# A change to a kernel

A Trainium2 kernel in raw Bass. Each change is traced through the code before it is run; then its result is given, and at the end why.

## The inputs

From the reference program:

~~~python
kernel_name = 'mk_decoder_preln_d1_seqx_r4_0f9587'
~~~

The reference program's inputs, by name, type and shape:

~~~text
x: float32 [4, 512, 512]
ctx_512: float32 [4, 512, 128]
L0_attn_wq_w: float32 [512, 512]
L0_attn_wq_b: float32 [512]
L0_attn_wk_w: float32 [512, 128]
L0_attn_wk_b: float32 [128]
L0_attn_wv_w: float32 [512, 128]
L0_attn_wv_b: float32 [128]
L0_attn_o_w: float32 [512, 512]
L0_attn_o_b: float32 [512]
L0_xattn_W: float32 [1, 256]
L0_xattn_b: float32 [1]
L0_ffn_gate_w: float32 [8, 512]
L0_ffn_w1: float32 [8, 512, 704]
L0_ffn_w2: float32 [8, 352, 512]
L0_ffn_sw1: float32 [352, 512]
L0_ffn_sw2: float32 [352, 512]
L0_ffn_sw3: float32 [512, 352]
~~~

## The kernel

This version passes the check below. Parts that the changes do not touch are left out, as marked.

~~~python
from contextlib import ExitStack
import concourse.bass as bass
from concourse import mybir
F32 = mybir.dt.float32
F16 = mybir.dt.float16
BF16 = mybir.dt.bfloat16
I32 = mybir.dt.int32
U32 = mybir.dt.uint32
ALU = mybir.AluOpType
ACT = mybir.ActivationFunctionType
AX = mybir.AxisListType
B, T, D = 4, 512, 512
P = 128
NT = T // P
KC = D // P
HEADS, KVH, DK = 16, 4, 32
REP = HEADS // KVH
CTX = 128
NE, FF = 8, 352
TOK = B * T
TT = TOK // P
RT = (2 * TOK + NE * (P - 1)) // P
# ... lines 23 to 27 left out
WSCALE = 256.0
# ... lines 29 to 34 left out
SLAB = 3
# ... lines 36 to 51 left out
    def __init__(self, eng, sem, base=0):
        self.eng, self.sem, self.base, self.n = eng, sem, base, 0
    def link(self, ins, carrier=None):
# ... lines 55 to 60 left out
def decoder_kernel(nc, x, ctx, wq, wk, wv, bqk, bv, wo, bo, wi, wj, b_x, gate, w1, w2, cosT, sinT,
                   out, h3d, xsd, x3d, disp, yd):
# ... lines 63 to 66 left out
    with ExitStack() as stack:
# ... lines 68 to 71 left out
        W = sb("W", [P, (NE + 1) * WN], F16)
        ident = sb("ident", [P, P], F32)
        stage = sb("stage", [P, W1N + W2N], F32)
        arena = sb("arena", [P, ARENA], F32)
        used = {"w": SLAB * WN // 2, "a": 0}
        Wf = W[:, :].bitcast(F32)
        def take(where, n):
            o = used[where]
            used[where] = o + n
            assert used[where] <= ((NE + 1) * WN // 2 if where == "w" else ARENA), (where, used)
            return (Wf if where == "w" else arena)[:, o:o + n]
# ... lines 83 to 88 stand in the diff
        xlo = xparts[:, KC * T // 2:].bitcast(F16).rearrange("p (k t) -> p k t", k=KC)
        oT_hi, oT_lo = xhi, xlo
        wqkv_hi = take16("w", KC * NQKV).rearrange("p (k n) -> p k n", k=KC)
        wqkv_lo = take16("w", KC * NQKV).rearrange("p (k n) -> p k n", k=KC)
        wo_hi = take16("w", KC * D).rearrange("p (k n) -> p k n", k=KC)
        wo_lo = take16("w", KC * D).rearrange("p (k n) -> p k n", k=KC)
        pT = take("w", 4 * 2 * T).rearrange("p (s h q) -> p s h q", s=4, h=2)
        cos_sb = take("w", T)
        sin_sb = take("w", T)
        th = take("w", NT * T).rearrange("p (t m) -> p t m", t=NT)
        wo_stage = th
        Qst = take16("w", HEADS * T).rearrange("p (h t) -> p h t", h=HEADS)
        qk_hi = take16("w", 5 * T).rearrange("p (c t) -> p c t", c=5)
        qk_lo = take16("w", 5 * T).rearrange("p (c t) -> p c t", c=5)
        ctx_sb = take("w", NT * CTX).rearrange("p (t d) -> p t d", t=NT)
        ctxT = take("w", T)
        bo_sb = take("w", D)
        bv_sb = take("w", P)
        wj_sb = take("w", P)
        V = take("w", NT * P).rearrange("p (t d) -> p t d", t=NT)
        ones32 = take("w", DK)
        mk = take("w", P // 2).bitcast(BF16)
        identb = take("w", P // 2).bitcast(BF16)
# ... lines 112 to 127 stand in the diff
        qb = take("a", 2 * T).rearrange("p (s t) -> p s t", s=2)
        t1 = take("a", 2 * T).rearrange("p (s t) -> p s t", s=2)
        sh = take("a", T)
        rot = take("a", T)
        recip = rot
        Vn = sh.rearrange("p (t d) -> p t d", t=NT)
        zero = take("a", D)
        nm_hi = take16("a", T)
        nm_lo = take16("a", T)
        ps = stack.enter_context(nc.psum_tensor("ps", [P, 8, 512], F32))
# ... lines 138 to 151 left out
        st_out = sem("st_out")
# ... lines 153 to 165 left out
        sj_ps = sem("sj_ps")
# ... lines 167 to 180 left out
        xrb_ok = sem("xrb_ok")
        op_ps = sem("op_ps")
        x2_ok = sem("x2_ok")
        x3_ok = sem("x3_ok")
        h3_ok = sem("h3_ok")
        whi_ok = sem("whi_ok")
        wlo_ok = sem("wlo_ok")
        row_in = [sem(f"row_in{i}") for i in range(B)]
# ... lines 189 to 199 left out
        blo_ok = sem("blo_ok")
# ... lines 201 to 209 left out
        lg_ok = sem("lg_ok")
        g_in = sem("g_in")
        g_ok = sem("g_ok")
        bconst = sem("bconst")
# ... lines 214 to 232 left out
        table_ok = sem("table_ok")
        ub = {"o": 0}
        def takeb(n):
            o = ub["o"]
            ub["o"] = o + n
# ... lines 238 to 279 stand in the diff
        ge = Wf[:, fb0 + 4 * D:fb0 + 8 * D].rearrange("p (s c d) -> p s c d", s=2, c=2)
        fin = stage[:, 4 * D:6 * D].rearrange("p (s d) -> p s d", s=2)
        xs = stage[:, 6 * D:8 * D].rearrange("p (s d) -> p s d", s=2)
        def static(v):
            return isinstance(v, int)
        def w_cols(off, o, n, rows_=P):
            return W[0:rows_, off + o:off + o + n] if static(off) else W[0:rows_, bass.ds(off + o, n)]
        def dram_rows(t_, base, n=P):
            return t_[base:base + n, :] if static(base) else t_[bass.ds(base, n), :]
        def pipeline(eng, base, n, step):
            loops = max(0, (n - 6) // 2) if n > ST else 0
            first = 4 if loops else 0
            for i in range(first):
                step(i, (i + base) % 2, i // 2)
            if loops:
                with eng.Fori(0, loops) as j:
                    step(j * 2 + 4, 0, j + 2)
                    step(j * 2 + 5, 1, j + 2)
            for i in range(first + 2 * loops, n + 2):
                step(i, (i + base) % 2, i // 2)
        def batches(eng, stage_fn):
            stage_fn(0)
            with eng.Fori(1, B - 2) as b:
                stage_fn(b)
            stage_fn(B - 2)
            stage_fn(B - 1)
# ... lines 306 to 312 stand in the diff
        def _(sp):
            def load_x(b):
                sp.wait_ge(xt_ok, b * NT)
                sp.dma_start(xb, dram_rows(x_rows, b * T, T).rearrange("(t p) d -> p t d", p=P)).then_inc(x_in, 16)
            def load_ctx(b):
                sp.wait_ge(ctxT_ps, b)
                sp.dma_start(ctx_sb, dram_rows(ctx_rows, b * T, T).rearrange("(t p) d -> p t d", p=P))\
# ... lines 320 to 337 left out
            def load_xr(b):
                sp.wait_ge(st_out, 16 * 2 * NT * b)
                sp.dma_start(xr, dram_rows(x_rows, b * T, T).rearrange("(t p) d -> p t d", p=P)).then_inc(xr_in, 16)
            def store_rows(b):
                for t in range(NT):
                    sp.wait_ge(x3_ok, NT * b + t + 1)
                    sp.dma_start(dram_rows(x3d, b * T + t * P), x2[:, t, :]).then_inc(st_out, 16)
                for t in range(NT):
                    sp.wait_ge(h3_ok, NT * b + t + 1)
                    sp.dma_start(dram_rows(h3d, b * T + t * P), xr[:, t, :]).then_inc(st_out, 16)
            load_x(0)
            for lo, n, src in ((0, D, wq), (D, P, wk), (D + P, P, wv)):
                sp.dma_start(wstage[:, :, lo:lo + n], src.rearrange("(k p) n -> p k n", p=P)).then_inc(wqkv_in, 16)
            for dst, src in ((bqk_sb[:, 0:5], bqk), (cos_sb, cosT), (sin_sb, sinT), (bv_sb, bv), (wj_sb, wj),
                             (wi_sb[:, 0:1], wi), (bx_sb[:, 0:1], b_x), (bo_sb, bo)):
# ... lines 353 to 358 left out
            with sp.Fori(0, RT) as i:
                sp.dma_start(disp[bass.ds(i * P, P), :], zero).then_inc(zeroed, 16)
            def batch(b):
                load_negmax(b)
                if has(b, 2):
                    load_x(b + 2)
                if has(b, -1):
                    store_rows(b - 1)
                load_xr(b)
                if has(b, 1):
# ... lines 369 to 381 stand in the diff
                src, src0 = (disp, 0) if mode == "routed" else (h3d, first * P)
                dst, dst0 = {"shared": (xsd, 0), "routed": (yd, 0), "final": (out_rows, first * P)}[mode]
                def load(i, slot):
                    if not (static(i) and i + fb < 2):
                        sp.wait_ge(bt_ps, i + (base - 1))
                    sp.dma_start(bx[:, slot, :], dram_rows(src, i * P + src0)).then_inc(b_in[slot], 16)
                def step(i, k, h):
                    if not static(i) or i + 2 < n:
                        load(i + 2, k)
                    if not static(i) or i >= 2:
                        sp.wait_ge(y_ok, i + (fb - 1))
                        sp.dma_start(dram_rows(dst, i * P + (dst0 - 2 * P)), yb[:, k, :]).then_inc(y_out[k], 16)
                        if mode == "final":
# ... lines 395 to 397 left out
                    if mode != "routed" and i < n:
                        sp.dma_start(x3b[:, i % 2, :], x3d[(first + i) * P:(first + i + 1) * P, :])\
                            .then_inc(x3_in[i % 2], 16)
                    if mode == "final" and i < n:
                        sp.dma_start(xs[:, i % 2, :], xsd[i * P:(i + 1) * P, :]).then_inc(xs_in[i % 2], 16)
                    if mode == "shared":
# ... lines 404 to 420 stand in the diff
            sp.wait_ge(sc_out[1], 32 * (TT - first_rows))
            tiles(TT + ST, RT, "routed")
            for k in range(2):
                sp.wait_ge(y_out[k], 16 * (ST // 2))
            tiles(TT + ST + RT, ST, "final")
            for k in range(2):
                sp.wait_ge(y_out[k], 16 * ((TT + RT + 1 - k) // 2))
                sp.wait_ge(fin_out[k], 16 * (ST // 2))
        @block.gpsimd
        def _(pool):
            pool.memset(ident[:, :], 0.0).then_inc(pz, 1)
# ... lines 432 to 435 left out
            pool.affine_select(out=ident[:, :], in_=ident[:, :], compare_op=ALU.not_equal, fill=1.0, base=0,
# ... lines 437 to 440 left out
            pool.tensor_copy(identb, ident[:, :]).then_inc(consts_ok, 1)
            def rope_cos(b):
                for k in range(5):
                    pool.wait_ge(qb_ok, 5 * b + k + 1)
                    pool.wait_ge(rope_ok, 5 * b + max(0, k - 1))
                    pool.tensor_tensor(t1[:, k % 2, :], qb[:, k % 2, :], cos_sb, ALU.mult).then_inc(t1_ok, 1)
            def add_bias(b):
                pool.wait_ge(xr_in, 16 * b + 16)
                for t in range(NT):
                    pool.tensor_tensor(xr[:, t, :], xr[:, t, :], bo_sb, ALU.add).then_inc(xrb_ok, 1)
# ... lines 451 to 456 left out
            def load_expert(s):
                for h in range(2):
                    if not (static(s) and s == 0):
                        pool.wait_ge(wlo_ok, s * 2 + (h - 1))
                    src = (w1, w2)[h]
                    src = src[s:s + 1] if static(s) else src[bass.ds(s, 1)]
# ... lines 463 to 478 left out
            pool.wait_ge(st_out, 16 * 2 * NT * B)
# ... lines 480 to 482 left out
            pool.affine_select(out=lt_b, in_=lt_b, compare_op=ALU.is_gt, fill=0.0, base=0,
                               pattern=[[1, P]], channel_multiplier=-1).then_inc(bconst, 1)
            for dst, pattern in ((iota8, [[0, TT], [1, NE]]), (it128, [[0, NE], [P, 16]]), (itile, [[1, RT], [0, NE]])):
                pool.iota(dst, pattern=pattern, base=0, channel_multiplier=0,
                          allow_small_or_imprecise_dtypes=True).then_inc(bconst, 1)
# ... lines 488 to 493 stand in the diff
            for k in range(2):
                pool.wait_ge(y_out[k], 16 * ((ST + RT + 1 - k) // 2))
            pool.wait_ge(dn_ps, ST + RT)
            for t in range(ST):
                if t >= 2:
                    pool.wait_ge(fin_ok, t - 1)
                    pool.wait_ge(y_ok, ST + RT + t - 1)
                for c in range(2):
                    pool.indirect_dma_start(gd[:, t % 2, c, :], None, yd[:, :],
                                            bass.IndirectOffsetOnAxis(ap=slot_i[:, c, ST + t:ST + t + 1], axis=0))\
                        .then_inc(gd_in[t % 2], 16)
                for c in range(2):
                    pool.indirect_dma_start(ge[:, t % 2, c, :], None, yd[:, :],
                                            bass.IndirectOffsetOnAxis(ap=slot_i[:, c, t:t + 1], axis=0))\
                        .then_inc(ge_in[t % 2], 16)
        @block.scalar
        def _(a):
            def project(b):
                a.wait_ge(proj_ok, 7 * b)
                for t in range(NT):
                    a.wait_ge(xt_ok, NT * b + t + 1)
                    a.activation(xhi[:, :, t * P:(t + 1) * P],
                                 ps[:, XT_BANK[t], :].rearrange("p (k t) -> p k t", k=KC), ACT.Copy).then_inc(xhi_ok, 1)
                if static(b) and b == 0:
                    a.wait_ge(par_in, 16 * NPAR)
                for k in range(5):
                    a.wait_ge(proj_ok, 7 * b + k + 1)
                    a.wait_ge(rope_ok, 5 * b + max(0, k - 1))
                    a.activation(qb[:, k % 2, :], ps[:, PROJ_BANK[k], :], ACT.Identity,
                                 bias=bqk_sb[:, CHUNK[k]:CHUNK[k] + 1], scale=1.0 / WSCALE).then_inc(qb_ok, 1)
            def context(b):
                a.wait_ge(ctxT_ps, b + 1)
                a.activation(ctxT, ps[:, 4, :], ACT.Copy).then_inc(ctxT_ok, 1)
                a.wait_ge(sj_ps, b + 1)
                a.wait_ge(sib_ok, b + 1)
                a.wait_ge(x3_ok, NT * b)
                if static(b) and b == 0:
                    a.wait_ge(wo_ok, 1)
                for t in range(NT):
                    a.activation(th[:, t, :], ps[:, 4, :], ACT.Tanh, bias=sib[:, t:t + 1], scale=0.5).then_inc(th_ok, 1)
# ... lines 534 to 549 left out
            def high_part(s, half):
                o, dst, n, _ = halves[half]
                if static(s) and s > SLAB:
                    a.wait_ge(stage_sp[half], (s - SLAB) * 16)
                    if s >= NE - 1:
                        a.wait_ge(sc_out[0], 32 * first_rows)
                    if s == NE:
                        a.wait_ge(sc_out[1], 32 * (TT - first_rows))
                else:
                    a.wait_ge(stage_in[half], s * 16 + 16)
                a.activation(w_cols(s * WN, dst, n), stage[:, o:o + n], ACT.Copy, scale=WSCALE).then_inc(whi_ok, 1)
            a.wait_ge(wqkv_in, 48)
            a.activation(wqkv_hi[:, :, 0:D], wstage[:, :, 0:D], ACT.Copy, scale=WSCALE)
            a.activation(wqkv_hi[:, :, D:NQKV], wstage[:, :, D:NQKV], ACT.Copy, scale=WSCALE).then_inc(wqkv_hi_ok, 1)
# ... lines 564 to 570 left out
            a.activation(wo_hi, wo_stage, ACT.Copy, scale=WSCALE).then_inc(wo_hi_ok, 1)
            def batch(b):
# ... lines 573 to 576 left out
                context(b)
                if has(b, 1):
                    copy_values(b + 1)
                    for half in range(2):
                        high_part(b, half)
            batches(a, batch)
            def router():
                def step(i, k):
                    a.wait_ge(bt_ps, i + 1)
                    if not static(i) or i >= 2:
                        a.wait_ge(lg_ps, i - 1)
                    a.activation(bhi[:, k, :, :], ps[:, 6 * k, :].rearrange("p (k t) -> p k t", k=KC), ACT.Copy)\
# ... lines 589 to 596 stand in the diff
            def tiles(base, n, mode):
                fb = base - TT
                def hi_part(i, k):
                    a.wait_ge(bt_ps, i + (base + 1))
                    if static(i) and i + fb < 2:
                        a.wait_ge(lg_ps, TT)
                    else:
                        a.wait_ge(up_ps, i + (fb - 1))
                    a.activation(bhi[:, k, :, :], ps[:, 0, :].rearrange("p (k t) -> p k t", k=KC), ACT.Copy)\
                        .then_inc(bhi_ok, 1)
                def step(i, k, h):
                    if not static(i) or i < n:
# ... lines 609 to 611 left out
                        a.activation(sil[:, k, :], ps[:, 1 + 2 * k, 0:FF], ACT.Silu, scale=1.0 / WSCALE)\
# ... lines 613 to 615 left out
                    if not static(i) or 1 <= i <= n:
                        a.wait_ge(at_ps, i + fb)
                        if not static(i) or i + fb >= 3:
                            a.wait_ge(dn_ps, i + (fb - 2))
                        a.activation(ahi[:, 1 - k, :, :], ps[:, 5, 0:3 * P].rearrange("p (k t) -> p k t", k=3), ACT.Copy)\
                            .then_inc(ahi_ok, 1)
                    if mode == "routed" and (not static(i) or i >= 2):
                        a.wait_ge(dn_ps, i + (fb - 1))
                        a.wait_ge(y_out[k], h * 16 + (fb // 2 - 1) * 16)
# ... lines 625 to 639 stand in the diff
        @block.vector
        def _(v):
            def newton(ch, mv_, nw_):
                var, half, tmp, y = (nw_[:, i, :] for i in range(4))
                ch.link(v.tensor_scalar(var, mv_[:, :, 1], EPS, None, ALU.add))
                ch.link(v.tensor_scalar(tmp.bitcast(I32), var.bitcast(I32), 1, None, ALU.arith_shift_right))
                ch.link(v.tensor_scalar(half, var, -0.5, None, ALU.mult))
                ch.link(v.tensor_scalar(y.bitcast(I32), tmp.bitcast(I32), -1, MAGIC, ALU.mult, ALU.add))
                for _ in range(3):
                    ch.link(v.tensor_tensor(tmp, y, y, ALU.mult))
                    ch.link(v.tensor_tensor(tmp, tmp, half, ALU.mult))
                    ch.link(v.scalar_tensor_tensor(out=y, in0=tmp, scalar=1.5, in1=y, op0=ALU.add, op1=ALU.mult))
# ... lines 652 to 660 left out
            def x_stats(b, ch):
                v.wait_ge(x_in, 16 * b + 16)
                norm_stats(ch, xb, stats, mv)
            def x_divide():
                for t in range(NT):
                    v.tensor_scalar(xb[:, t, :], xb[:, t, :], mv[:, t, 0:1], nw[:, 3, t:t + 1], ALU.subtract,
                                    ALU.mult).then_inc(xn_ok, 1)
# ... lines 668 to 699 left out
            def values(b):
                for half in range(2):
                    v.wait_ge(proj_ok, 7 * b + 6 + half)
# ... lines 703 to 707 left out
            def maxima(b):
# ... lines 709 to 717 left out
                v.scalar_tensor_tensor(out=nm_lo[0:HEADS, :], in0=ps[0:HEADS, 5, :], scalar=-1.0,
                                       in1=nm_hi[0:HEADS, :], op0=ALU.mult, op1=ALU.subtract).then_inc(nmlo_ok, 1)
            def normalise(b, c):
                v.wait_ge(pv_ok, PAIRS * b + (8 * c + 8))
                v.wait_ge(oTp_ok, KVH * b + c)
                rc0 = 2 * c + 1
                v.reciprocal(recip, ps[:, GROUP_BANK[c] + 1, :]).then_inc(rc_ok, 1)
                v.wait_ge(rc_ok, b * (2 * KVH) + rc0)
                v.tensor_tensor(recip, ps[:, GROUP_BANK[c], :], recip, ALU.mult).then_inc(oT_ok, 1)
                v.wait_ge(oT_ok, KVH * b + (c + 1))
                v.tensor_copy(oT_hi[:, c, :], recip).then_inc(rc_ok, 1)
                v.wait_ge(rc_ok, b * (2 * KVH) + (rc0 + 1))
                v.tensor_tensor(oT_lo[:, c, :], recip, oT_hi[:, c, :], ALU.subtract).then_inc(oTp_ok, 1)
            def context(b):
                v.wait_ge(si_ps, b + 1)
                v.wait_ge(th_ok, NT * b)
                v.tensor_scalar(sib, ps[:, 5, 0:NT], bx_sb[:, 0:1], 0.5, ALU.add, ALU.mult).then_inc(sib_ok, 1)
            def add_output(b, t):
                if t == 0:
                    v.wait_ge(st_out, 16 * 2 * NT * b)
                v.wait_ge(op_ps, NT * b + (t + 1))
                v.wait_ge(xrb_ok, NT * b + (t + 1))
                v.scalar_tensor_tensor(out=x2[:, t, :], in0=ps[:, OUT_BANK[t], :], scalar=1.0 / WSCALE,
                                       in1=xr[:, t, :], op0=ALU.mult, op1=ALU.add).then_inc(x2_ok, 1)
            def after_chain(b):
                return Chain(v, ch_op, b * N_AFTER)
            def x2_stats(b, ch):
                v.wait_ge(x2_ok, NT * b + NT)
                norm_stats(ch, x2, stats2, mv2)
                newton(ch, mv2, nw2)
                ch.link(v.tensor_tensor(lnB, mv2[:, :, 0], nw2[:, 3, :], ALU.mult))
                v.tensor_scalar(lnA, nw2[:, 3, :], 0.4, 1.0, ALU.mult, ALU.add)
                ch.link(v.tensor_scalar(lnB, lnB, -0.4, 0.3, ALU.mult, ALU.add))
            def form_x3(b, ch):
                v.wait_ge(th_ok, NT * b + NT)
                for t in range(NT):
                    ch.link(v.tensor_scalar(x2[:, t, :], x2[:, t, :], lnA[:, t:t + 1], lnB[:, t:t + 1], ALU.mult,
                                            ALU.add))
                    v.scalar_tensor_tensor(out=x2[:, t, :], in0=th[:, t, :], scalar=0.3, in1=x2[:, t, :],
                                           op0=ALU.mult, op1=ALU.add).then_inc(x3_ok, 1)
            def x3_stats(b, ch):
                v.wait_ge(x3_ok, NT * b + NT)
                norm_stats(ch, x2, stats2, mv2)
                newton(ch, mv2, nw2)
            def form_h3(b, ch):
                for t in range(NT):
                    v.tensor_scalar(xr[:, t, :], x2[:, t, :], mv2[:, t, 0:1], nw2[:, 3, t:t + 1], ALU.subtract,
                                    ALU.mult).then_inc(h3_ok, 1)
                assert ch.n == N_AFTER, ch.n
            def low_part(s, half):
                o, dst, n, _ = halves[half]
                v.wait_ge(whi_ok, s * 2 + (half + 1))
                v.scalar_tensor_tensor(out=w_cols(s * WN, dst + n, n), in0=stage[:, o:o + n], scalar=WSCALE,
                                       in1=w_cols(s * WN, dst, n), op0=ALU.mult, op1=ALU.subtract).then_inc(wlo_ok, 1)
# ... lines 772 to 775 left out
            v.scalar_tensor_tensor(out=wqkv_lo.rearrange("p k n -> p (k n)"), in0=stage[:, 0:KC * NQKV], scalar=WSCALE,
                                   in1=wqkv_hi.rearrange("p k n -> p (k n)"), op0=ALU.mult,
# ... lines 778 to 783 left out
            v.scalar_tensor_tensor(out=wo_lo, in0=wo_stage, scalar=WSCALE, in1=wo_hi, op0=ALU.mult,
                                   op1=ALU.subtract).then_inc(wo_ok, 1)
            def batch(b):
# ... lines 787 to 791 left out
                ch = after_chain(b - 1) if has(b, -1) else None
                if ch:
                    x2_stats(b - 1, ch)
                normalise(b, 0)
                if ch:
                    form_x3(b - 1, ch)
                normalise(b, 1)
                if ch:
# ... lines 800 to 810 stand in the diff
                if has(b, 1):
                    low_part(b, 0)
                add_output(b, 1)
                if has(b, 1):
                    low_part(b, 1)
                add_output(b, 2)
                if has(b, 2):
# ... lines 818 to 855 stand in the diff
                for t in range(TT):
                    ins = v.max(srt[:, t, :], LG[:, t, :])
                rch.link(ins)
                for t in range(TT):
                    ins = v.max_index(sidx[:, t, :], srt[:, t, :], LG[:, t, :])
                rch.link(ins)
                v.tensor_tensor(EX, srt, srt[:, :, 0:1].to_broadcast([P, TT, NE]), ALU.subtract).then_inc(diff_ok, 1)
                for c in range(2):
                    rch.link(v.tensor_copy(idx_f[:, c, :], sidx[:, :, c]))
                for c, one_hot in ((0, M1), (1, M2)):
                    rch.link(v.tensor_tensor(one_hot, iota8, idx_f[:, c, :].unsqueeze(2).to_broadcast([P, TT, NE]),
                                             ALU.is_equal))
                v.tensor_tensor(Mb, M1.rearrange("p t e -> p (t e)"), M2.rearrange("p t e -> p (t e)"), ALU.add)\
                    .then_inc(mb_ok, 1)
            def count_pairs():
                v.wait_ge(cnt_ps, 1)
                tot = ps[:, 7, TT * NE:2 * TT * NE].rearrange("p (t e) -> p t e", t=TT)
                rch.link(v.memset(pre[:, 0, :], 0.0))
                for t in range(1, TT):
                    rch.link(v.tensor_tensor(pre[:, t, :], tot[:, t - 1, :], pre[:, t - 1, :], ALU.add))
                rch.link(v.tensor_tensor(nte[:, 0, :], tot[:, TT - 1, :], pre[:, TT - 1, :], ALU.add))
                rch.link(v.tensor_tensor(cmp, it128, nte[:, 0, :].unsqueeze(2).to_broadcast([P, NE, 16]), ALU.is_lt))
                rch.link(v.tensor_reduce(nte[:, 1, :], cmp, AX.X, ALU.add))
# ... lines 879 to 881 left out
            def place_pairs():
# ... lines 883 to 885 left out
                v.tensor_scalar(toff[:, 0:RT], toff_f[:, 0:RT], float(WN), None, ALU.add).then_inc(table_ok, 1)
# ... lines 887 to 893 left out
                v.tensor_copy(slot_i, slot_f).then_inc(route_ok, 1)
# ... lines 895 to 905 left out
            def tiles(base, n, mode):
                fb = base - TT
                def lo_part(i, k):
                    v.wait_ge(bhi_ok, i + (base + 1))
                    v.tensor_tensor(blo[:, k, :, :], ps[:, 0, :].rearrange("p (k t) -> p k t", k=KC), bhi[:, k, :, :],
                                    ALU.subtract).then_inc(blo_ok, 1)
# ... lines 912 to 922 left out
                def step(i, k, h):
                    if not static(i) or i < n:
# ... lines 925 to 927 left out
                        v.scalar_tensor_tensor(out=act[:, k, :], in0=ps[:, 2 + 2 * k, 0:FF], scalar=1.0 / WSCALE,
                                               in1=sil[:, k, :], op0=ALU.mult, op1=ALU.mult).then_inc(act_ok, 1)
                    if not static(i) or i + 1 < n:
                        lo_part(i + 1, 1 - k)
                    if not static(i) or 1 <= i <= n:
                        v.wait_ge(ahi_ok, i + fb)
                        v.tensor_tensor(alo[:, 1 - k, :, :], ps[:, 5, 0:3 * P].rearrange("p (k t) -> p k t", k=3),
                                        ahi[:, 1 - k, :, :], ALU.subtract).then_inc(alo_ok, 1)
                    if mode == "final" and i >= 2:
# ... lines 937 to 946 left out
                        add_rows(x3b[:, s, :], gd, ST + i - 2, s).then_inc(x3g_ok, 1)
                        v.wait_ge(x3g_ok, i - 1)
                    if mode != "routed" and i >= 2:
                        s, seen = i % 2, i // 2
                        v.wait_ge(dn_ps, i + (fb - 1))
                        v.wait_ge(x3_in[s], 16 * seen + (16 * (ST // 2) if mode == "final" else 0))
                        if i + fb >= 4:
                            v.wait_ge(y_out[k], 16 * ((i - 2 + fb) // 2))
                        v.scalar_tensor_tensor(out=yb[:, k, :], in0=ps[:, 6, :], scalar=1.0 / WSCALE, in1=x3b[:, s, :],
                                               op0=ALU.mult, op1=ALU.add).then_inc(y_ok, 1)
                    if mode == "shared":
                        if i == 0:
                            place_pairs()
# ... lines 960 to 972 stand in the diff
        @block.tensor
        def _(pe):
            def project(b):
                for t in range(NT):
                    pe.wait_ge(xn_ok, NT * b + (t + 1))
                    if t < 2:
                        pe.wait_ge(v_ok, 2 * b)
                    for k in range(KC):
                        ins = pe.transpose(ps[:, XT_BANK[t], k * P:(k + 1) * P], xb[:, t, k * P:(k + 1) * P], ident[:, :])
# ... lines 982 to 987 left out
                for k, c in enumerate(CHUNK):
# ... lines 989 to 991 left out
                    for wpart, xpart in terms:
# ... lines 993 to 996 left out
                        for kc in range(KC):
                            ins = pe.matmul(ps[:, PROJ_BANK[k], :], wpart[:, kc, c * P:(c + 1) * P], xpart[:, kc, :],
                                            start=(n == 0), stop=(n == 3 * KC - 1))
                            n += 1
                    ins.then_inc(proj_ok, 1)
                for half in range(2):
                    pe.wait_ge(qb_ok, 5 * b + (4 + half))
# ... lines 1004 to 1011 left out
            def context(b):
                pe.wait_ge(ctx_ld, 16 * b + 16)
                pe.wait_ge(oT_ok, KVH * b + 3)
                for t in range(NT):
                    ins = pe.transpose(ps[:, 4, t * P:(t + 1) * P], ctx_sb[:, t, :], ident[:, :])
                ins.then_inc(ctxT_ps, 1)
                pe.wait_ge(ctxT_ok, b + 1)
                for t in range(NT):
                    ins = pe.matmul(ps[:, 5, t:t + 1], ctxT[:, t * P:(t + 1) * P], wi_sb[:, 0:1], start=True, stop=True)
                ins.then_inc(si_ps, 1)
                pe.matmul(ps[:, 4, :], wj_sb, ctxT, start=True, stop=True).then_inc(sj_ps, 1)
            def row_scores(b):
                pe.wait_ge(kst_in, 16 * 3 * KVH * b + 16 * 3 * KVH)
                pe.wait_ge(qst_in, 16 * 3 * REP * b + 16 * 3 * REP)
                for u in range(PAIRS):
# ... lines 1027 to 1029 left out
                    elif u == 2:
                        pe.wait_ge(x2_ok, NT * b)
# ... lines 1032 to 1043 left out
                pe.wait_ge(x2_ok, NT * b)
# ... lines 1045 to 1083 left out
            def output(b):
# ... lines 1085 to 1088 left out
                for t in range(NT):
                    if t >= 2:
                        pe.wait_ge(x2_ok, NT * b + (t - 1))
                    n = 0
                    for opart, wpart in ((oT_hi, wo_hi), (oT_hi, wo_lo), (oT_lo, wo_hi)):
                        for c in range(KC):
                            ins = pe.matmul(ps[:, OUT_BANK[t], :], opart[:, c, t * P:(t + 1) * P], wpart[:, c, :],
                                            start=(n == 0), stop=(n == 3 * KC - 1))
# ... lines 1097 to 1102 left out
            def batch(b):
                row_scores(b)
                if has(b, 1):
                    project(b + 1)
                attend(b)
                context(b)
                output(b)
# ... lines 1110 to 1120 stand in the diff
                    if i >= 2:
                        pe.wait_ge(lg_ok, i - 1)
                    n = 0
                    for left, g in ((bhi, g_hi), (bhi, g_lo), (blo, g_hi)):
                        for c in range(KC):
                            ins = pe.matmul(ps[:, 7 - 2 * k, 0:NE], left[:, k, c, :], g[:, c, :], start=(n == 0),
                                            stop=(n == 3 * KC - 1))
                            n += 1
                    ins.then_inc(lg_ps, 1)
                for i in range(TT + 1):
                    if i < TT:
                        transpose_rows(i, i % 2)
                    if i >= 1:
                        logits(i - 1, (i - 1) % 2)
            def tiles(base, n, mode):
                fb = base - TT
                def transpose_rows(i, k, h):
                    pe.wait_ge(b_in[k], 16 * ((i + fb) // 2 + 1) if static(i) else h * 16 + (fb // 2 + 1) * 16)
                    pe.wait_ge(blo_ok, i + base)
                    for c in range(KC):
                        ins = pe.transpose(ps[:, 0, c * P:(c + 1) * P], bx[:, k, c * P:(c + 1) * P], ident[:, :])
                    ins.then_inc(bt_ps, 1)
                def expert_of(i):
                    if mode != "routed":
                        return 0
                    at = toff[0:1, i:i + 1] if static(i) else toff[0:1, bass.ds(i, 1)]
# ... lines 1147 to 1161 left out
                def down(i, k):
# ... lines 1163 to 1166 left out
                    for left, part in ((ahi, 0), (ahi, 1), (alo, 0)):
                        for c, (_, r) in enumerate(FCH):
                            ins = pe.matmul(ps[:, 6, :], left[0:r, k, c, :],
                                            w_cols(off, 2 * W1N + part * W2N + c * D, D, r), start=(n == 0), stop=(n == 8))
                            n += 1
                    ins.then_inc(dn_ps, 1)
                def step(i, k, h):
# ... lines 1174 to 1177 left out
                    if not static(i) or 1 <= i <= n:
# ... lines 1179 to 1181 left out
                        for c, (o, r) in enumerate(FCH):
                            ins = pe.transpose(ps[0:r, 5, c * P:(c + 1) * P], act[:, 1 - k, o:o + r], ident[:, :])
                        ins.then_inc(at_ps, 1)
                    if not static(i) or i >= 2:
                        down(i - 2, k)
                transpose_rows(0, base % 2, 0)
                if mode == "shared":
                    pe.wait_ge(mb_ok, 1)
                    pe.wait_ge(lg_ok, TT)
# ... lines 1191 to 1196 stand in the diff
            tiles(TT, ST, "shared")
            pe.wait_ge(wlo_ok, 2 * (NE + 1))
            pe.wait_ge(table_ok, 1)
            pe.wait_ge(route_ok, 1)
            tiles(TT + ST, RT, "routed")
            tiles(TT + ST + RT, ST, "final")
def rope_tables():
    import numpy as np
    half = DK // 2
    inv = (1.0 / 10000.0 ** (np.arange(half, dtype=np.float32) / np.float32(half))).astype(np.float32)
    ang = np.arange(T, dtype=np.float32)[None, :] * inv[:, None]
# ... lines 1208 to 1210 left out
def kernel(**inputs):
# ... lines 1212 to 1219 left out
    w1 = np.concatenate([np.concatenate([g["L0_ffn_sw1"].T, g["L0_ffn_sw2"].T], axis=1)[None], g["L0_ffn_w1"]])
    w2 = np.concatenate([g["L0_ffn_sw3"].T[None], g["L0_ffn_w2"]])
    w2 = np.concatenate([w2, np.zeros((NE + 1, len(FCH) * P - FF, D), np.float32)], axis=1)
    ins = {
        "x": g["x"], "ctx": g["ctx_512"], "wq": g["L0_attn_wq_w"], "wk": g["L0_attn_wk_w"], "wv": g["L0_attn_wv_w"],
        "bqk": np.concatenate([g["L0_attn_wq_b"], g["L0_attn_wk_b"]]).reshape(5, P).T,
        "bv": np.broadcast_to(g["L0_attn_wv_b"], (P, P)),
        "wo": g["L0_attn_o_w"], "bo": np.broadcast_to(g["L0_attn_o_b"], (P, D)),
        "wi": W12[0, :CTX].reshape(CTX, 1), "wj": np.broadcast_to(W12[0, CTX:].reshape(CTX, 1), (CTX, P)),
# ... lines 1229 to 1242 left out
~~~

## The check

Each version is built for the chip and then run in the instruction-level simulator with its race detector on. The run must end, and the outputs must be finite and agree with the reference within bounds. A version can fail by a data race, a semaphore race, a deadlock, NaN or inf, wrong values, a read of memory that it has not written, or a refusal by the build. The simulator fills memory that was never written with NaN and refuses most reads of bytes that still belong to an earlier tile.

## Change 1, to the kernel above

~~~diff
--- before.py
+++ after.py
@@ -83,6 +83,16 @@
         def take16(where, n):
             return take(where, n // 2).bitcast(F16)
         wstage = stage[:, 0:KC * NQKV].rearrange("p (k n) -> p k n", k=KC)
+        stats = take("w", NT * 6).rearrange("p (t s) -> p t s", t=NT)
+        mv = take("w", NT * 2).rearrange("p (t s) -> p t s", t=NT)
+        stats2 = take("w", NT * 6).rearrange("p (t s) -> p t s", t=NT)
+        mv2 = take("w", NT * 2).rearrange("p (t s) -> p t s", t=NT)
+        nw = take("w", 16).rearrange("p (k t) -> p k t", k=4)
+        nw2 = take("w", 16).rearrange("p (k t) -> p k t", k=4)
+        sib = take("w", 4)
+        lnA = take("w", 4)
+        lnB = take("w", 4)
+        bx_sb = take("w", 2)
         xb = take("w", NT * D).rearrange("p (t d) -> p t d", t=NT)
         xparts = take("w", KC * T)
         xhi = xparts[:, 0:KC * T // 2].bitcast(F16).rearrange("p (k t) -> p k t", k=KC)
@@ -112,16 +122,6 @@
         m = take("w", NT * HEADS).rearrange("p (t h) -> p t h", t=NT)
         bqk_sb = take("w", 6)
         wi_sb = take("w", 2)
-        bx_sb = take("w", 2)
-        stats = take("w", NT * 6).rearrange("p (t s) -> p t s", t=NT)
-        mv = take("w", NT * 2).rearrange("p (t s) -> p t s", t=NT)
-        stats2 = take("w", NT * 6).rearrange("p (t s) -> p t s", t=NT)
-        mv2 = take("w", NT * 2).rearrange("p (t s) -> p t s", t=NT)
-        nw = take("w", 16).rearrange("p (k t) -> p k t", k=4)
-        nw2 = take("w", 16).rearrange("p (k t) -> p k t", k=4)
-        sib = take("w", 4)
-        lnA = take("w", 4)
-        lnB = take("w", 4)
         x2 = take("a", NT * D).rearrange("p (t d) -> p t d", t=NT)
         xr = take("a", NT * D).rearrange("p (t d) -> p t d", t=NT)
         Kst = take16("a", KVH * T).rearrange("p (c t) -> p c t", c=KVH)
@@ -238,42 +238,44 @@
             assert ub["o"] <= ARENA, ub["o"]
             return arena[:, o:o + n]
         bx = takeb(2 * D).rearrange("p (s d) -> p s d", s=2)
+        yb = takeb(2 * D).rearrange("p (s d) -> p s d", s=2)
+        x3b = takeb(2 * D).rearrange("p (s d) -> p s d", s=2)
+        cmp = takeb(NE * 16).rearrange("p (e k) -> p e k", e=NE)
+        pre = takeb(TT * NE).rearrange("p (t e) -> p t e", t=TT)
+        M1 = takeb(TT * NE).rearrange("p (t e) -> p t e", t=TT)
+        M2 = takeb(TT * NE).rearrange("p (t e) -> p t e", t=TT)
+        idx_f = takeb(2 * TT).rearrange("p (c t) -> p c t", c=2)
+        w12 = takeb(2 * TT).rearrange("p (c t) -> p c t", c=2)
+        slot_f = takeb(2 * TT).rearrange("p (c t) -> p c t", c=2)
+        slot_i = takeb(2 * TT).bitcast(I32).rearrange("p (c t) -> p c t", c=2)
+        zs = takeb(4 * TT).rearrange("p (c t) -> p c t", c=4)
+        Mb = takeb(TT * NE // 2).bitcast(BF16)
+        srt = takeb(TT * 8).rearrange("p (t e) -> p t e", t=TT)
+        assert ub["o"] <= 2 * NT * D
+        ub["o"] = 2 * NT * D
         bhi = takeb(D).bitcast(F16).rearrange("p (s k t) -> p s k t", s=2, k=KC)
         blo = takeb(D).bitcast(F16).rearrange("p (s k t) -> p s k t", s=2, k=KC)
-        sil = takeb(2 * FF).rearrange("p (s f) -> p s f", s=2)
-        act = takeb(2 * FF).rearrange("p (s f) -> p s f", s=2)
-        ahi = takeb(3 * P).bitcast(F16).rearrange("p (s k t) -> p s k t", s=2, k=3)
-        alo = takeb(3 * P).bitcast(F16).rearrange("p (s k t) -> p s k t", s=2, k=3)
-        yb = takeb(2 * D).rearrange("p (s d) -> p s d", s=2)
-        x3b = takeb(2 * D).rearrange("p (s d) -> p s d", s=2)
         lsr = takeb(3 * TT * NE)
         LG = lsr[:, 0:TT * NE].rearrange("p (t e) -> p t e", t=TT)
         sidx = lsr[:, TT * NE:2 * TT * NE].bitcast(U32).rearrange("p (t e) -> p t e", t=TT)
         R = lsr[:, 2 * TT * NE:].rearrange("p (t e) -> p t e", t=TT)
         cmt = lsr[:, 0:RT * NE].rearrange("p (i e) -> p i e", i=RT)
-        srt = takeb(TT * 8).rearrange("p (t e) -> p t e", t=TT)
         EX = takeb(TT * NE).rearrange("p (t e) -> p t e", t=TT)
-        M1 = takeb(TT * NE).rearrange("p (t e) -> p t e", t=TT)
-        M2 = takeb(TT * NE).rearrange("p (t e) -> p t e", t=TT)
-        pre = takeb(TT * NE).rearrange("p (t e) -> p t e", t=TT)
+        g_f = EX[:, 0:KC, :]
+        g_hi = takeb(KC * NE // 2).bitcast(F16).rearrange("p (k e) -> p k e", k=KC)
+        g_lo = takeb(KC * NE // 2).bitcast(F16).rearrange("p (k e) -> p k e", k=KC)
+        sil = takeb(2 * FF).rearrange("p (s f) -> p s f", s=2)
+        act = takeb(2 * FF).rearrange("p (s f) -> p s f", s=2)
+        ahi = takeb(3 * P).bitcast(F16).rearrange("p (s k t) -> p s k t", s=2, k=3)
+        alo = takeb(3 * P).bitcast(F16).rearrange("p (s k t) -> p s k t", s=2, k=3)
         iota8 = takeb(TT * NE).rearrange("p (t e) -> p t e", t=TT)
         it128 = takeb(NE * 16).rearrange("p (e k) -> p e k", e=NE)
-        cmp = takeb(NE * 16).rearrange("p (e k) -> p e k", e=NE)
         itile = takeb(RT * NE).rearrange("p (i e) -> p i e", i=RT)
-        Mb = takeb(TT * NE // 2).bitcast(BF16)
         lt_b = takeb(P // 2).bitcast(BF16)
         on_b = takeb(P // 2).bitcast(BF16)
-        idx_f = takeb(2 * TT).rearrange("p (c t) -> p c t", c=2)
-        w12 = takeb(2 * TT).rearrange("p (c t) -> p c t", c=2)
-        slot_f = takeb(2 * TT).rearrange("p (c t) -> p c t", c=2)
-        slot_i = takeb(2 * TT).bitcast(I32).rearrange("p (c t) -> p c t", c=2)
-        zs = takeb(4 * TT).rearrange("p (c t) -> p c t", c=4)
         nte = takeb(4 * NE).rearrange("p (c e) -> p c e", c=4)
         toff_f = takeb(RT + 1)
         toff = takeb(RT + 1).bitcast(I32)
-        g_hi = takeb(KC * NE // 2).bitcast(F16).rearrange("p (k e) -> p k e", k=KC)
-        g_lo = takeb(KC * NE // 2).bitcast(F16).rearrange("p (k e) -> p k e", k=KC)
-        g_f = EX[:, 0:KC, :]
         rows16 = Wf[:, (NE - 1) * WN // 2:(NE - 1) * WN // 2 + TT * D].rearrange("p (t d) -> p t d", t=TT)
         fb0 = WN // 2
         gd = Wf[:, fb0:fb0 + 4 * D].rearrange("p (s c d) -> p s c d", s=2, c=2)
@@ -306,7 +308,7 @@
         def has(b, ahead):
             return not static(b) or 0 <= b + ahead < B
         first_rows = -(-(WN // 2) // D)
-        units_at = ((), (0,), (1,), (2, 3), (4, 5), (6,), (7,), (8,), (9,), ())
+        units_at = ((), (0, 1), (2,), (3, 4), (5,), (6, 7), (8,), (9,), (10,), (11,))
         halves = ((0, 0, W1N, 2 * FF), (W1N, 2 * W1N, W2N, D))
         block = stack.enter_context(nc.Block())
         @block.sync
@@ -369,13 +371,18 @@
                     load_stacks(b + 1)
                     load_ctx(b + 1)
             batches(sp, batch)
+            sp.wait_ge(sj_ps, B)
+            sp.wait_ge(xrb_ok, NT * B)
+            sp.dma_start(g_f, gate.rearrange("(k p) e -> p k e", p=P)).then_inc(g_in, 16)
+            def load_rows(b):
+                sp.dma_start(rows16[:, b * NT:(b + 1) * NT, :],
+                             h3d[b * T:(b + 1) * T, :].rearrange("(t p) d -> p t d", p=P)).then_inc(row_in[b], 16)
+            for b in range(B - 1):
+                load_rows(b)
             store_rows(B - 1)
             sp.wait_ge(zeroed, 16 * RT)
             sp.wait_ge(st_out, 16 * 2 * NT * B)
-            sp.dma_start(g_f, gate.rearrange("(k p) e -> p k e", p=P)).then_inc(g_in, 16)
-            for b in range(B):
-                sp.dma_start(rows16[:, b * NT:(b + 1) * NT, :],
-                             h3d[b * T:(b + 1) * T, :].rearrange("(t p) d -> p t d", p=P)).then_inc(row_in[b], 16)
+            load_rows(B - 1)
             def tiles(base, n, mode):
                 fb = base - TT
                 first = 0 if mode == "shared" else ST
@@ -404,17 +411,14 @@
                         for u in units_at[i]:
                             load_half(2 + u)
                 def load_half(u):
-                    if u < 2 * (NE + 1 - SLAB) - 2:
-                        sp.wait_ge(wlo_ok, 2 * SLAB + u + 1)
-                        s, half = SLAB + 1 + u // 2, u % 2
+                    if u < 2 * (NE + 1 - SLAB):
+                        sp.wait_ge(wlo_ok, 2 * SLAB + u - 1)
+                        s, half = SLAB + u // 2, u % 2
                         o, _, cols, r = halves[half]
                         sp.dma_start(stage[:, o:o + cols].rearrange("p (k n) -> p k n", n=r),
                                      (w1, w2)[half][s].rearrange("(k p) n -> p k n", p=P)).then_inc(stage_sp[half], 16)
                 for i in range(2):
                     load(i, (i + base) % 2)
-                if mode == "shared":
-                    for u in range(2):
-                        load_half(u)
                 pipeline(sp, base, n, step)
             tiles(TT, ST, "shared")
             sp.wait_ge(sc_out[0], 32 * first_rows)
@@ -488,6 +492,8 @@
             pool.wait_ge(zeroed, 16 * RT)
             pool.wait_ge(route_ok, 1)
             for t in range(TT):
+                if t % NT == 0:
+                    pool.wait_ge(row_in[t // NT], 16)
                 for c in range(2):
                     pool.indirect_dma_start(disp[:, :], bass.IndirectOffsetOnAxis(ap=slot_i[:, c, t:t + 1], axis=0),
                                             rows16[:, t, :], None).then_inc(sc_out[int(t >= first_rows)], 16)
@@ -589,8 +595,6 @@
                         .then_inc(bhi_ok, 1)
                 step(0, 0)
                 step(1, 1)
-                for half in range(2):
-                    high_part(SLAB, half)
                 with a.Fori(1, TT // 2) as j:
                     step(j * 2, 0)
                     step(j * 2 + 1, 1)
@@ -625,15 +629,14 @@
                         a.activation(yb[:, k, :], ps[:, 6, :], ACT.Copy, scale=1.0 / WSCALE).then_inc(y_ok, 1)
                     if mode == "shared":
                         for u in units_at[i]:
-                            high_part(SLAB + 1 + u // 2, u % 2)
+                            high_part(SLAB + u // 2, u % 2)
                         if i == 2:
                             a.wait_ge(diff_ok, 1)
                             a.activation(EX, EX, ACT.Exp).then_inc(e_ok, 1)
                 hi_part(0, base % 2)
                 pipeline(a, base, n, step)
-            a.wait_ge(h3_ok, NT * B)
+            router()
             a.wait_ge(st_out, 16 * 2 * NT * B)
-            router()
             tiles(TT, ST, "shared")
             tiles(TT + ST, RT, "routed")
             tiles(TT + ST + RT, ST, "final")
@@ -800,11 +803,11 @@
                     x3_stats(b - 1, ch)
                     form_h3(b - 1, ch)
                 normalise(b, 2)
+                normalise(b, 3)
+                context(b)
                 if has(b, 2):
                     xch = x_chain(b + 2)
                     x_stats(b + 2, xch)
-                normalise(b, 3)
-                context(b)
                 if has(b, 2):
                     newton(xch, mv, nw)
                 add_output(b, 0)
@@ -818,38 +821,35 @@
                     x_divide()
                 add_output(b, 3)
             batches(v, batch)
-            ch = after_chain(B - 1)
-            x2_stats(B - 1, ch)
-            form_x3(B - 1, ch)
-            x3_stats(B - 1, ch)
-            form_h3(B - 1, ch)
-            v.wait_ge(st_out, 16 * 2 * NT * B)
             rch = Chain(v, r_dve)
             v.wait_ge(g_in, 16)
             rch.link(v.tensor_scalar(g_f, g_f, WSCALE, None, ALU.mult))
             v.memset(ps[96:P, 5, 2 * P:3 * P], 0.0).then_inc(g_ok, 1)
             rch.link(v.tensor_copy(g_hi, g_f))
             v.tensor_tensor(g_lo, g_f, g_hi, ALU.subtract).then_inc(g_ok, 1)
-            def router():
+            def route_tiles(first, last):
                 def lo_part(i, k):
                     v.wait_ge(bhi_ok, i + 1)
                     v.tensor_tensor(blo[:, k, :, :], ps[:, 6 * k, :].rearrange("p (k t) -> p k t", k=KC), bhi[:, k, :, :],
                                     ALU.subtract).then_inc(blo_ok, 1)
                 def take_logits(i, k):
                     v.wait_ge(lg_ps, i + 1)
-                    row = LG[:, i, :] if static(i) else LG[:, bass.ds(i, 1), :].rearrange("p o e -> p (o e)")
-                    v.tensor_scalar(row, ps[:, 7 - 2 * k, 0:NE], 1.0 / WSCALE, None, ALU.mult).then_inc(lg_ok, 1)
-                lo_part(0, 0)
-                lo_part(1, 1)
-                take_logits(0, 0)
-                for half in range(2):
-                    low_part(SLAB, half)
-                with v.Fori(1, TT // 2) as j:
-                    lo_part(j * 2, 0)
-                    take_logits(j * 2 - 1, 1)
-                    lo_part(j * 2 + 1, 1)
-                    take_logits(j * 2, 0)
-                take_logits(TT - 1, 1)
+                    v.tensor_scalar(LG[:, i, :], ps[:, 7 - 2 * k, 0:NE], 1.0 / WSCALE, None, ALU.mult).then_inc(lg_ok, 1)
+                for i in range(first, last):
+                    lo_part(i, i % 2)
+                    if i >= 1:
+                        take_logits(i - 1, (i - 1) % 2)
+                if last == TT:
+                    take_logits(TT - 1, 1)
+            ch = after_chain(B - 1)
+            route_tiles(0, NT)
+            x2_stats(B - 1, ch)
+            route_tiles(NT, 2 * NT)
+            form_x3(B - 1, ch)
+            route_tiles(2 * NT, 3 * NT)
+            x3_stats(B - 1, ch)
+            form_h3(B - 1, ch)
+            route_tiles(3 * NT, TT)
             def best_two():
                 v.wait_ge(bconst, 5)
                 v.wait_ge(lg_ok, TT)
@@ -960,13 +960,13 @@
                         if i == 2:
                             weigh_pairs()
                         for u in units_at[i]:
-                            low_part(SLAB + 1 + u // 2, u % 2)
+                            low_part(SLAB + u // 2, u % 2)
                 lo_part(0, base % 2)
                 if mode == "shared":
                     best_two()
                     count_pairs()
                 pipeline(v, base, n, step)
-            router()
+            v.wait_ge(st_out, 16 * 2 * NT * B)
             tiles(TT, ST, "shared")
             tiles(TT + ST, RT, "routed")
             tiles(TT + ST + RT, ST, "final")
@@ -1110,11 +1110,16 @@
             batches(pe, batch)
             def router():
                 def transpose_rows(i, k):
-                    pe.wait_ge(row_in[i // NT], 16)
+                    own = i >= (B - 1) * NT
+                    if own:
+                        pe.wait_ge(h3_ok, i + 1)
+                    else:
+                        pe.wait_ge(row_in[i // NT], 16)
                     if i >= 2:
                         pe.wait_ge(blo_ok, i - 1)
                     for c in range(KC):
-                        ins = pe.transpose(ps[:, 6 * k, c * P:(c + 1) * P], rows16[:, i, c * P:(c + 1) * P], ident[:, :])
+                        row = (xr[:, i % NT, :] if own else rows16[:, i, :])[:, c * P:(c + 1) * P]
+                        ins = pe.transpose(ps[:, 6 * k, c * P:(c + 1) * P], row, ident[:, :])
                     ins.then_inc(bt_ps, 1)
                 def logits(i, k):
                     pe.wait_ge(blo_ok, i + 1)
@@ -1191,6 +1196,7 @@
                     pe.matmul(ps[:, 7, 0:TT * NE], lt_b, Mb, start=True, stop=True)
                     pe.matmul(ps[:, 7, TT * NE:2 * TT * NE], on_b, Mb, start=True, stop=True).then_inc(cnt_ps, 1)
                 pipeline(pe, base, n, step)
+            pe.wait_ge(x2_ok, NT * B)
             pe.wait_ge(g_ok, 2)
             router()
             pe.wait_ge(wlo_ok, 2)
~~~

### Trace

1. The diff in order.
   - Small norm tiles (`stats` … `bx_sb`) move to the front of the "w" area.
   - The phase-two arena layout is reordered, with a jump to `2 * NT * D`.
   - `units_at` gets 12 units.
   - SP: `g_in` and `load_rows(0..2)` move ahead of `store_rows(B - 1)`. `load_half` is renumbered and its two leading calls go.
   - Pool: the scatter waits on `row_in`.
   - ACT: slab 3 moves from the router into shared tiles, and the router starts before the `st_out` wait.
   - DVE: `x_stats` moves after `context`. Routing is unrolled and interleaved with batch 3's norm, and the `st_out` wait moves later.
   - PE: rows 12 to 15 are transposed from `xr`. A wait on `x2_ok` is added.

2. The "w" offsets in floats. WN = 8704, so the area starts at 13056. The moved tiles take 110, to 13166. Then `xb` ends at 15214, `xparts` 17262, the four weight tiles 22382, `pT` 26478, cos/sin 27502, `th` 29550, `Qst` 33646, `qk_lo` 36206, `ctx_sb` 36718, `bo_sb` 37742, `V` 38510 and `wi_sb` 38742, under 39168. `rows16` is 30464 to 38656. The norm tiles formerly lay near its end; now they lie outside it.

3. Does the early `load_rows(0..2)`, 30464 to 36608, overwrite live data? It covers `Qst`, the qk tiles and part of `ctx_sb`. SP waits `sj_ps` 4, raised by PE's last context matmul, after row scores and the context transposes. `th` ends at 29550. Are the h3d rows of batch 2 stored? `load_xr(3)` waited `st_out` 16*2*4*3 = 384, all stores of batches 0 to 2, earlier on the same SP. Row block 3 loads after `st_out` 512. Both closed.

4. Do PE's rows 12 to 15 exist in time? `h3_ok` reaches 13 when `form_h3(3)` writes `xr` tile 0, and PE waits `i + 1` = 13 for i = 12. DVE reaches `form_h3` after `route_tiles(8, 12)`, whose last waits are `bhi_ok` 12 and `lg_ps` 11. PE gives logits 10 at trip 11, before it blocks on row 12. First trips: `lo_part(0)` needs `bhi_ok` 1, from ACT after `bt_ps` 1, needing `x2_ok` 16, already raised by `add_output`. No cycle.

5. Slab staging. Shared trip 1 runs units 0 and 1: slab 3, `stage_in` 64, as the else branch asks. `load_half(2)` waits `wlo_ok` 6 + 2 - 1 = 7, the low part of unit 0, then loads s = 4 with `stage_sp` 16. ACT's unit 2 at trip 2 waits (4-3)*16 = 16. The last is unit 11 at trip 9, s = 8, waiting 80 on `stage_sp[1]`; SP loads u = 2 to 11, five per half. The counts agree. SP's load of tile 2, in trip 0, precedes its `load_half(2)`, so DVE can reach the low parts.

6. Arena phase one: `x2` 0–2048, `xr` –4096, `Kst` –5120, `qb` –6144, `t1` –7168, `sh` –7680, `rot` –8192, `zero` 8192–8704, then `nm_hi` and `nm_lo`. RT = 5112 // 128 = 39. New phase two: `bx` –1024, `yb` –2048, `x3b` –3072, small routing tiles to 3968, jump to 4096, `bhi` –4608, `blo` –5120, `lsr` –5504, `EX` –5632, gates –5664, `sil` –6368, `act` –7072, `ahi` –7456, `alo` –7840, `iota8` –7968, `it128` –8096, `itile` –8408, `lt_b` –8472, `on_b` –8536, `nte` –8568, then `toff_f`, `toff`.

7. Do router tiles clobber batch 3's live rows? `bhi`, `blo`, `LG` and `EX` lie at or above 4096, over `Kst` and `qb`, whose readers finished before `x2_ok` 16 or `sj_ps` 4. `x3b` lies over `xr` read by PE: SP's trip 0 first does `load(2)`, waiting `bt_ps` 17, past all 16 router transposes. `srt` and `M1` follow `lg_ok` 16. `bx` over `x2` follows `st_out` 512. Closed.

8. Which tiles now lie on `zero`? `itile` (tail), `lt_b`, `on_b`, `nte`, `toff_f` and `toff`. `zero` is the source of 39 DMAs, `sp.dma_start(disp[...], zero).then_inc(zeroed, 16)`. In the old layout `itile` ended at 7992, `lt_b` at 8120 and `on_b` at 8184, all below 8192. The old DVE tiles on `zero` came after `g_in`, itself issued after SP's `zeroed` wait.

9. Are DVE's `nte` and `toff` ordered now that `g_in` is early? `count_pairs` waits `cnt_ps`, which PE raises after `transpose_rows(0, ...)` of shared tiles. That waits `b_in`, a load SP issues after `sp.wait_ge(zeroed, 16 * RT)`. That chain closes the DVE side.

10. Are Pool's writes ordered? Pool does `pool.wait_ge(st_out, 16 * 2 * NT * B)`, then `affine_select(out=lt_b...)` and the three `iota`s including `itile`. Its own `pool.wait_ge(zeroed, 16 * RT)` stands after them, before the scatter. Does `st_out` imply `zeroed`? The stores are issued by `store_rows(B - 1)` before SP's `zeroed` wait, and earlier printed SP waits are on other semaphores. The Trainium skill's DMA page states that DMAs from one issuing queue do not complete in FIFO order and only the first DMA's full semaphore count orders them. So a store's completion says nothing of the zeroing reads of `zero`. Nothing printed orders Pool's writes to 8192–8536 after those reads. Lines 463 to 478 and 480 to 482 are left out, though the later `zeroed` wait would be idle if they held one.

11. PSUM. DVE's memset of bank 5 comes after `add_output(3)` on DVE and `g_in`; PE writes logits to bank 5 only after `g_ok` 2. Router banks 0 and 6 start after `x2_ok` 16. These hold.

12. Weighing. Routing order, staging counts and row loads close. The one open place is Pool writing `itile` and `lt_b` over the source of the zeroing DMAs without their semaphore: an unordered write against DMA reads. In time the DMAs finish far earlier, so values and progress would survive; the race detector is what would stop it. The forecast is a data race.

Verdict before the run: it fails with a data race (chance of passing: 27 in 100).

### Result

The version passed the check.

## Why change 1 passed

A near version failed with a data race:

~~~text
RaceCondition: Single-core race (core 0)
WRITE(arena) without proper synchronization with prior op READ(arena) which is PE instruction #2233, but this WRITE is only synchronized with PE instructions through #2200.
Prior Instruction I-6804 :  PE Matmult wait:S[blo_ok]>=13 out=[dt.float32@ps_set:[[4096, 128], [1, 128]]] in=[dt.float32@ident_set:[[128, 128], [1, 128]], dt.float32@arena_set+3072:[[9552, 128], [1, 128]]] start_tensor_calc=True stop_tensor_calc=True is_transpose=True tile_size=(128, 128) tile_position=(0, 0) 
Current Instruction I-907 :  PL Iota out=[dt.float32@arena_set+3072:[[9552, 128], [1, 128]]] pattern=[[0, 8], [128, 16]] base=0 channel_multiplier=0  update:S[bconst]++1
~~~

From that version to this one:

~~~diff
--- before.py
+++ after.py
@@ -241,10 +241,15 @@
         yb = takeb(2 * D).rearrange("p (s d) -> p s d", s=2)
         x3b = takeb(2 * D).rearrange("p (s d) -> p s d", s=2)
-        it128 = takeb(NE * 16).rearrange("p (e k) -> p e k", e=NE)
         cmp = takeb(NE * 16).rearrange("p (e k) -> p e k", e=NE)
-        itile = takeb(RT * NE).rearrange("p (i e) -> p i e", i=RT)
         pre = takeb(TT * NE).rearrange("p (t e) -> p t e", t=TT)
         M1 = takeb(TT * NE).rearrange("p (t e) -> p t e", t=TT)
         M2 = takeb(TT * NE).rearrange("p (t e) -> p t e", t=TT)
+        idx_f = takeb(2 * TT).rearrange("p (c t) -> p c t", c=2)
+        w12 = takeb(2 * TT).rearrange("p (c t) -> p c t", c=2)
+        slot_f = takeb(2 * TT).rearrange("p (c t) -> p c t", c=2)
+        slot_i = takeb(2 * TT).bitcast(I32).rearrange("p (c t) -> p c t", c=2)
+        zs = takeb(4 * TT).rearrange("p (c t) -> p c t", c=4)
+        Mb = takeb(TT * NE // 2).bitcast(BF16)
+        srt = takeb(TT * 8).rearrange("p (t e) -> p t e", t=TT)
         assert ub["o"] <= 2 * NT * D
         ub["o"] = 2 * NT * D
@@ -264,14 +269,9 @@
         ahi = takeb(3 * P).bitcast(F16).rearrange("p (s k t) -> p s k t", s=2, k=3)
         alo = takeb(3 * P).bitcast(F16).rearrange("p (s k t) -> p s k t", s=2, k=3)
-        srt = takeb(TT * 8).rearrange("p (t e) -> p t e", t=TT)
         iota8 = takeb(TT * NE).rearrange("p (t e) -> p t e", t=TT)
-        Mb = takeb(TT * NE // 2).bitcast(BF16)
+        it128 = takeb(NE * 16).rearrange("p (e k) -> p e k", e=NE)
+        itile = takeb(RT * NE).rearrange("p (i e) -> p i e", i=RT)
         lt_b = takeb(P // 2).bitcast(BF16)
         on_b = takeb(P // 2).bitcast(BF16)
-        idx_f = takeb(2 * TT).rearrange("p (c t) -> p c t", c=2)
-        w12 = takeb(2 * TT).rearrange("p (c t) -> p c t", c=2)
-        slot_f = takeb(2 * TT).rearrange("p (c t) -> p c t", c=2)
-        slot_i = takeb(2 * TT).bitcast(I32).rearrange("p (c t) -> p c t", c=2)
-        zs = takeb(4 * TT).rearrange("p (c t) -> p c t", c=4)
         nte = takeb(4 * NE).rearrange("p (c e) -> p c e", c=4)
         toff_f = takeb(RT + 1)
~~~

The change most easily breaks at the arena bytes of `xr`. PE now reads rows 12 to 15 straight from them: `row = (xr[:, i % NT, :] if own else rows16[:, i, :])`. Pool writes its constants after only `st_out` 512, which shows that the stores are done but not that PE has read `xr`.

The near version had `it128` at 3072, after `bx`, `yb` and `x3b`. That is where `xr` tile 2 starts. The message names exactly this pair: a Pool Iota writing `arena_set+3072`, and a PE transpose waiting `blo_ok` 13, which is row 14.

Here `it128`, `itile`, `lt_b` and `on_b` lie at 7968 to 8536, beyond `xr`'s end at 4096. `ub["o"] = 2 * NT * D` sets that boundary. The tiles below it are, after `bx`, `yb` and `x3b`, `cmp` to `srt`, ending at 3968. Of these, DVE writes the routing tiles after `v.wait_ge(lg_ok, TT)`, so all sixteen logits and their transposes are done. SP's first `x3b` load follows the `bt_ps` 17 wait.

The rule comes from the message: a write needs synchronization with a prior read of the same bytes.

On a chip. No chip run of this version is shown, and a pass in the simulator leaves that open.

The trace in hindsight. Step 10 made the forecast wrong: "Nothing printed orders Pool's writes to 8192–8536 after those reads." The overlap with `zero` is recounted and correct, and the DMA page does say that completion is not FIFO per issuing engine. Its example, however, is a later DMA that uses fewer engines than the earlier one. The same page says that within one queue of one SDMA engine, a later descriptor's completion guarantees that an earlier one has finished reading. The zeroing DMAs and the later stores are all issued by SP over 128 partitions, which by that page puts both on all 16 engines. So "a store's completion says nothing of the zeroing reads of `zero`" is false: the full `st_out` count covers those earlier reads. The run flagged nothing there, though no run shows how the checker orders one queue's DMAs.

Step 7 asked the right question about `xr` and closed `x3b`, `srt`, `M1` and `bx`, but never put Pool's iotas to it. Step 6 had already placed `it128` at 7968 and `itile` to 8408. Setting those beside `xr` at 2048 to 4096 and Pool's `st_out` wait would have exposed the place the near version failed, and closed it. The other counts in steps 2 to 5 and step 11 hold on recount.

To carry over. When a change makes an engine read a buffer directly that was only stored before, list every later tile laid over it by another engine and check that its writer waits for that new reader, not merely for the store.
